# A change to a kernel

A Trainium2 kernel in raw Bass. Each change is traced through the code before it is run; then its result is given, and at the end why.

## The inputs

From the reference program:

~~~python
kernel_name = 'mk_cond_resid_d2_seqx_r4_4d42ba'
~~~

The reference program's inputs, by name, type and shape:

~~~text
x: float32 [32, 256, 256]
cond_1024: float32 [32, 256]
L0_cond_base_up: float32 [256, 256]
L0_cond_base_down: float32 [256, 256]
L0_cond_ln_gamma: float32 [256]
L0_cond_ln_beta: float32 [256]
L0_cond_W1: float32 [256, 256]
L0_cond_bias1: float32 [256]
L0_cond_W2: float32 [256, 8192]
L0_cond_bias2: float32 [8192]
L1_cond_W: float32 [256, 512]
L1_cond_b: float32 [256]
L1_cond_alpha: float32 [256]
~~~

## The kernel

This version passes the check below. Parts that the changes do not touch are left out, as marked.

~~~python
from contextlib import ExitStack
import concourse.bass as bass
from concourse import mybir
F32 = mybir.dt.float32
BF16 = mybir.dt.bfloat16
F16 = mybir.dt.float16
ACT = mybir.ActivationFunctionType
ALU = mybir.AluOpType
AX = mybir.AxisListType
P = 128
EPS = 1e-5
VARIANCE = 6
def build(nc, x, cond, base_up, base_down, gamma, beta, W1, bias1, W2, bias2, W, b, alpha, out):
    B, T, D = x.shape
    C = D // P
    R = W2.shape[1] // (4 * D)
    TB = 512 // B
    NBLK = T // TB
    TOK = B * TB
    BG = P // R
    G = B // BG
    HALF = TOK // 2
    TILE_B = P // TB
    TILES = TOK // P
    assert C == 2 and G == 2 and TILES == 4 and NBLK % 2 == 0 and NBLK >= 6
    with ExitStack() as ctx:
        def sb(name, shape, dt=F32):
            return ctx.enter_context(nc.sbuf_tensor(name, shape, dt))
        def bank(name):
            return ctx.enter_context(nc.psum_tensor(name, [P, 512], F32))
        def sem(name):
            return ctx.enter_context(nc.semaphore(name))
        pre_gate = [[bank(f"pre_gate{p}{m}") for m in range(C)] for p in range(2)]
        mlp = [bank(f"mlp{m}") for m in range(C)]
        rank_ps = bank("rank_ps")
        turn = bank("turn")
        ident = sb("ident", [P, P])
        mask = sb("mask", [P, TILE_B, TB])
        w_nat = sb("w_nat", [P, C, 2 * D])
        wT = sb("wT", [P, 2 * C, D])
        wh_rest = sb("wh_rest", [P, C, D])
        wh_part = sb("wh_part", [P, 3, C, D], BF16)
        down = sb("down", [P, C, D])
        up_nat = sb("up_nat", [P, C, D])
        upT = sb("upT", [P, C, D])
        ones_bf = sb("ones_bf", [P, TOK], BF16)
        b_rows = sb("b_rows", [P, D])
        b_rest = sb("b_rest", [P, D])
        b_hi = sb("b_hi", [P, D], BF16)
# ... lines 50 to 59 stand in the diff
        cond_sq = sb("cond_sq", [B, D])
        cond_n = sb("cond_n", [B, D])
        stat = sb("stat", [B, 8])
        cols = sb("cols", [P, 4, C])
        leak_col = sb("leak_col", [P, C])
        condT = sb("condT", [P, C, B])
        cT = sb("cT", [P, C, B])
        hidT0 = sb("hidT0", [P, C, B])
        x_nat = sb("x_nat", [P, 2, TILES, D])
        xT = sb("xT", [P, 2, C, TOK])
        u_sb = sb("u_sb", [P, G, 2, P])
        v_sb = sb("v_sb", [P, G, 2, P])
        hid = sb("hid", [P, C, TOK])
        zp = sb("zp", [P, 2, C, TB, B, 2])
        h_all = sb("h_all", [P, 2, C, TB, B])
        yT = sb("yT", [P, 2, C, TOK])
        y_nat = sb("y_nat", [P, 2, TILES, D])
        gl = sb("gl", [P, C, B, 2])
        pre = sb("pre", [P, C, B, 2])
        h_hi = sb("h_hi", [P, C, B], F16)
        h_lo = sb("h_lo", [P, C, B], F16)
        s_small, s_w, s_base, s_w1, s_bias2, s_x0 = (sem(n) for n in (
            "small_landed", "w_landed", "base_landed", "w1_landed", "bias2_landed", "cond_landed"))
        s_w2 = [sem(f"w2_landed{j}") for j in range(4)]
        s_zero = sem("zeroed")
# ... lines 85 to 91 stand in the diff
        y_stored = [sem(f"y_stored{p}") for p in range(2)]
        x_turned, x_copied = sem("x_turned"), sem("x_copied")
        y_turned, y_copied = sem("y_turned"), sem("y_copied")
        u_made, u_masked = sem("u_made"), sem("u_masked")
        v_made, v_masked = sem("v_made"), sem("v_masked")
        mid_made, hid_made = sem("mid_made"), sem("hid_made")
        mlp_made, z_made = sem("mlp_made"), sem("z_made")
        y_made = sem("y_made")
        gate_in, gate_out = sem("gate_in"), sem("gate_out")
        pre_made = sem("pre_made")
        hi_made, h_made, lo_made = sem("hi_made"), sem("h_made"), sem("lo_made")
        leaked = sem("leaked")
        def wait(eng, s, value):
            if not isinstance(value, int) or value > 0:
                eng.wait_ge(s, value)
# ... lines 107 to 115 left out
                body(n, n % 2, n // 2, n + 2 < NBLK, n + 1 < NBLK, True)
        block = ctx.enter_context(nc.Block())
        @block.sync
        def _(sp):
            def load_x(n, p):
                for q in range(TILES):
                    sp.dma_start(x_nat[:, p, q, :],
                                 x[q * TILE_B:(q + 1) * TILE_B, bass.ds(n * TB, TB), :]
                                 ).then_inc(x_landed[p], 16)
            def store_y(n, p, half):
# ... lines 126 to 147 stand in the diff
                    load_x(n + 3, 1 - p)
                if back:
                    for half in range(2):
                        wait(sp, y_copied, 4 * (n - 1) + 2 * half + 2)
                        store_y(n - 1, 1 - p, half)
            sp.wait_ge(x_turned, 2)
            load_x(2, 0)
            each_block(sp, body, peeled=4)
            for half in range(2):
                sp.wait_ge(y_copied, 4 * (NBLK - 1) + 2 * half + 2)
                store_y(NBLK - 1, (NBLK - 1) % 2, half)
            for p in range(2):
# ... lines 160 to 173 stand in the diff
                               base=0, pattern=[[-1, P]], channel_multiplier=1).then_inc(s_ident, 1)
            pool.memset(mask[:, :, :], 1.0).then_inc(s_mask, 1)
            pool.wait_ge(s_mask, 1)
            for rows in (slice(0, P // 2), slice(P // 2, P)):
                pool.affine_select(out=mask[rows], in_=mask[rows], compare_op=ALU.is_ge, fill=0.0,
                                   base=0, pattern=[[-R, TILE_B], [0, TB]], channel_multiplier=1).then_inc(s_mask, 1)
            pool.wait_ge(s_mask, 3)
# ... lines 181 to 186 stand in the diff
                if half == 0:
                    pe.wait_ge(x_landed[p], landed(n, p))
                    wait(pe, x_copied, 4 * n)
                    wait(pe, y_copied, 4 * (n - 3))
                else:
                    pe.wait_ge(x_copied, 4 * n + 2)
                for c in range(C):
                    for q in range(2):
                        mm = pe.transpose(turn[:, (2 * c + q) * P:(2 * c + q + 1) * P],
                                          x_nat[:, p, 2 * half + q, c * P:(c + 1) * P], ident[:, :])
                mm.then_inc(x_turned, 1)
            def turn_y(n, p, half):
                pe.wait_ge(y_made, 4 * n + 2 * half + 2)
                if half == 0:
                    pe.wait_ge(x_copied, 4 * min(n + 4, NBLK) if isinstance(n, int) else 4 * (n + 4))
                else:
                    pe.wait_ge(y_copied, 4 * n + 2)
                for q in range(2):
                    for c in range(C):
                        t0 = (2 * half + q) * P
                        mm = pe.transpose(turn[:, (2 * q + c) * P:(2 * q + c + 1) * P],
                                          yT[:, p, c, t0:t0 + P], ident[:, :])
                mm.then_inc(y_turned, 1)
# ... lines 210 to 218 stand in the diff
                    mm.then_inc(made, 1)
# ... lines 220 to 249 stand in the diff
                base(upT, hid[:, :, :], m, k, halves)
            def up_adapter(n, m):
                pe.wait_ge(v_masked, 4 * (n + 1))
                for g in range(G):
                    mm = pe.matmul(mlp[m][:, g * HALF:(g + 1) * HALF], a1T[:, g, m * P:(m + 1) * P],
                                   v_sb[:, g, :, :].rearrange("p j t -> p (j t)"), start=False, stop=(g == G - 1), skip_group_check=True)
                mm.then_inc(mlp_made, 1)
            def gate_bias(n, p, m):
# ... lines 258 to 292 stand in the diff
                    project_hid(n + 1, 0)
                if mid and s == 1:
                    project_hid(n + 1, 1)
                    up_base(n + 1, 0, 0, (0,))
                if mid and s == 2:
                    up_base(n + 1, 0, 0, (1,))
                    up_base(n + 1, 0, 1)
                if front and s == 3:
                    turn_x(n + 2, p, 1)
                if mid and s == 3:
                    up_base(n + 1, 1, 0)
                if mid and s == 4:
                    up_base(n + 1, 1, 1)
                    gate_bias(n + 1, q, 0)
                if mid and s == 5:
                    up_adapter(n + 1, 0)
                    gate_bias(n + 1, q, 1)
                if mid and s == 6:
                    up_adapter(n + 1, 1)
                if front and s == 7:
                    project_x(n + 2, p, 0)
                    project_x(n + 2, p, 1)
                if back and s == 8:
                    turn_y(n - 1, q, 0)
                if front and s == 8:
                    down_base(n + 2, p, 0, 0)
                if front and s == 9:
                    down_base(n + 2, p, 0, 1)
                if front and s == 10:
                    down_adapter(n + 2, 0)
                    down_base(n + 2, p, 1, 0, (0,))
                if back and s == 11:
                    turn_y(n - 1, q, 1)
                if front and s == 11:
                    down_base(n + 2, p, 1, 0, (1,))
                    down_base(n + 2, p, 1, 1, (0,))
                if front and s == 12:
                    down_base(n + 2, p, 1, 1, (1,))
                    down_adapter(n + 2, 1)
                if mid and s == 13:
                    gate_z(n + 1, q, 0, 0)
                    gate_z(n + 1, q, 1, 0, (0,))
                if mid and s == 14:
                    gate_z(n + 1, q, 1, 0, (1,))
                    gate_z(n + 1, q, 0, 1, (0,))
                if mid and s == 15:
                    gate_z(n + 1, q, 0, 1, (1,))
                    gate_z(n + 1, q, 1, 1)
            def step(n, p, s):
                if not (isinstance(n, int) and n == 0 and s == 0):
                    done = 2 * (TB * n + s) - 2
                    for k in range(C):
                        pe.wait_ge(hi_made, done + k + 1)
                        for m in range(C):
                            for w in range(3):
                                pe.matmul(pre_gate[p][m][:, s * B:(s + 1) * B],
                                          wh_part[:, w, k, m * P:(m + 1) * P], h_hi[:, k, :],
                                          start=False, stop=False, skip_group_check=True)
                    for k in range(C):
                        pe.wait_ge(lo_made, done + k + 1)
                        for m in range(C):
                            for w in range(2):
                                mm = pe.matmul(pre_gate[p][m][:, s * B:(s + 1) * B],
                                               wh_part[:, w, k, m * P:(m + 1) * P], h_lo[:, k, :],
                                               start=False, stop=(k == C - 1 and w == 1),
                                               skip_group_check=True)
                            if k == C - 1:
                                mm.then_inc(gate_in, 1)
            def turned(dst, src, n_in=P):
                pe.transpose(dst, src, ident[0:n_in, 0:n_in]).then_inc(s_prep_pe, 1)
# ... lines 363 to 431 stand in the diff
                    side_work(s, n, p, front, mid, back)
            each_block(nc.tensor, body)
            turn_y(NBLK - 1, (NBLK - 1) % 2, 0)
            turn_y(NBLK - 1, (NBLK - 1) % 2, 1)
        @block.scalar
        def _(act):
            def copy_x(n, p, half, c):
                if c == 0:
                    act.wait_ge(x_turned, 2 * n + half + 1)
                    wait(act, z_made, 4 * (n - 1))
                act.activation(xT[:, p, c, half * HALF:(half + 1) * HALF],
                               turn[:, c * HALF:(c + 1) * HALF], ACT.Copy).then_inc(x_copied, 1)
            def copy_y(n, p, half, q):
                if q == 0:
                    act.wait_ge(y_turned, 2 * n + half + 1)
                    if half == 0:
# ... lines 448 to 458 stand in the diff
                for c in range(C):
                    act.wait_ge(gate_in, t2 + c + 1)
                    act.activation(gl[:, c, :, 0], pre_gate[p][c][:, s * B:(s + 1) * B],
                                   ACT.Tanh, scale=0.5).then_inc(gate_out, 1)
                for c in range(C):
                    act.wait_ge(pre_made, t2 + c + 1)
                    act.activation(h_hi[:, c, :], pre[:, c, :, 1], ACT.Tanh).then_inc(hi_made, 1)
                    act.activation(h_all[:, p, c, s, :], pre[:, c, :, 1], ACT.Tanh).then_inc(h_made, 1)
            def side_work(s, n, p, front, mid, back):
                q = 1 - p
                if front and s in (1, 2):
                    copy_x(n + 2, p, 0, s - 1)
                if front and s in (4, 5):
                    copy_x(n + 2, p, 1, s - 4)
                if back and s in (9, 10):
                    copy_y(n - 1, q, 0, s - 9)
                if front and s in (11, 12):
                    gelu_piece(n + 2, 0, s - 11)
                if back and s in (12, 13):
# ... lines 478 to 497 stand in the diff
                    step(n, p, s)
                    side_work(s, n, p, front, mid, back)
            each_block(nc.scalar, body)
            for half in range(2):
                for q in range(2):
                    copy_y(NBLK - 1, (NBLK - 1) % 2, half, q)
        @block.vector
        def _(dve):
            def mask_piece(n, made, masked, dst, g, j):
                if g == 0 and j == 0:
                    dve.wait_ge(made, n + 1)
                rows = slice(j * P // 2, (j + 1) * P // 2)
                dve.tensor_tensor(dst[rows, g, j, :], rank_ps[rows, g * P:(g + 1) * P],
                                  mask[rows, :, :].rearrange("p b s -> p (b s)"), ALU.mult).then_inc(masked, 1)
            def y_piece(n, p, g, c):
                if g == 0 and c == 0:
                    dve.wait_ge(h_made, 2 * TB * (n + 1))
                    wait(dve, y_turned, 2 * (n - 1))
                bs = slice(g * BG, (g + 1) * BG)
                dve.scalar_tensor_tensor(
                    yT[:, p, c, g * HALF:(g + 1) * HALF].rearrange("p (b s) -> p b s", b=BG),
                    zp[:, p, c, :, bs, 1].rearrange("p s b -> p b s"), 2.0,
                    h_all[:, p, c, :, bs].rearrange("p s b -> p b s"), ALU.mult, ALU.add).then_inc(y_made, 1)
            def z_piece(n, p, m, g):
                if g == 0:
                    dve.wait_ge(mlp_made, 2 * n + m + 1)
                    if m == 0:
                        wait(dve, y_made, 4 * (n - 1))
                c0 = g * HALF
                dve.scalar_tensor_tensor(
                    zp[:, p, m, :, g * BG:(g + 1) * BG, 1].rearrange("p s b -> p b s"),
                    mlp[m][:, c0:c0 + HALF].rearrange("p (b s) -> p b s", b=BG), 0.5,
                    xT[:, p, m, c0:c0 + HALF].rearrange("p (b s) -> p b s", b=BG),
                    ALU.mult, ALU.add).then_inc(z_made, 1)
            def leak_h(c, state, p, s):
                dve.scalar_tensor_tensor(gl[:, c, :, 1], state, leak_col[:, c:c + 1],
                                         zp[:, p, c, s, :, 1], ALU.mult, ALU.add).then_inc(leaked, 1)
            def step(n, p, s, front, mid, back):
                t = TB * n + s
                for c in range(C):
                    dve.wait_ge(gate_out, 2 * t + c + 1)
                    dve.wait_ge(leaked, 2 * t + c + 1)
                    dve.tensor_tensor_scan(pre[:, c, :, :].rearrange("p b j -> p (b j)"),
                                           zp[:, p, c, s, :, :].rearrange("p b j -> p (b j)"),
                                           gl[:, c, :, :].rearrange("p b j -> p (b j)"),
                                           0.0, ALU.mult, ALU.add).then_inc(pre_made, 1)
# ... lines 544 to 548 left out
                if not (isinstance(n, int) and t == T - 1):
                    if s == TB - 1:
                        dve.wait_ge(z_made, 4 * (n + 2))
                    for c in range(C):
                        leak_h(c, h_all[:, p, c, s, :], *((p, s + 1) if s < TB - 1 else (1 - p, 0)))
            def side_work(s, n, p, front, mid, back):
                q = 1 - p
                if back and s in (0, 1):
                    y_piece(n - 1, q, 0, s)
                if mid and s in (2, 3):
                    for j in range(2):
                        mask_piece(n + 1, v_made, v_masked, v_sb, s - 2, j)
                if back and s in (4, 5):
                    y_piece(n - 1, q, 1, s - 4)
                if mid and s in (6, 7):
                    z_piece(n + 1, q, 0, s - 6)
                if mid and s in (8, 9):
                    z_piece(n + 1, q, 1, s - 8)
            def late_side_work(s, n, p, front):
                if front and s in (8, 9):
                    for j in range(2):
                        mask_piece(n + 2, u_made, u_masked, u_sb, s - 8, j)
            chain = [0]
            def link(ins):
                chain[0] += 1
                ins.then_inc(s_dve, 1)
                dve.wait_ge(s_dve, chain[0])
            dve.memset(b_rows[:, :], 0.0).then_inc(s_zero, 1)
            dve.wait_ge(s_x0, 16)
            link(dve.tensor_reduce(stat[:, 0:1], cond_sb[:, :], AX.X, ALU.add))
            link(dve.tensor_scalar(stat[:, 1:2], stat[:, 0:1], 1.0 / D, None, ALU.mult))
            link(dve.tensor_scalar(cond_n[:, :], cond_sb[:, :], stat[:, 1:2], None, ALU.subtract))
            link(dve.tensor_tensor(cond_sq[:, :], cond_n[:, :], cond_n[:, :], ALU.mult))
            link(dve.tensor_reduce(stat[:, 5:6], cond_sq[:, :], AX.X, ALU.add))
            link(dve.tensor_scalar(stat[:, 2:3], stat[:, 5:6], 1.0 / D, EPS, ALU.mult, ALU.add))
            dve.wait_ge(s_act, 1)
            link(dve.reciprocal(stat[:, 4:5], stat[:, 3:4]))
# ... lines 586 to 607 stand in the diff
            link(dve.tensor_copy(wh_part[:, 1, :, :], wh_rest[:, :, :]))
            link(dve.tensor_tensor(wh_part[:, 2, :, :], wh_rest[:, :, :], wh_part[:, 1, :, :], ALU.subtract))
            link(dve.memset(b_part[:, :], 0.0))
            link(dve.tensor_copy(b_hi[:, :], b_rows[:, :]))
            link(dve.tensor_tensor(b_rest[:, :], b_rows[:, :], b_hi[:, :], ALU.subtract))
            link(dve.tensor_copy(b_mid[:, :], b_rest[:, :]))
# ... lines 614 to 651 stand in the diff
                    late_side_work(s, n, p, front)
            each_block(nc.vector, body)
            for g in range(G):
                for c in range(C):
                    y_piece(NBLK - 1, (NBLK - 1) % 2, g, c)
_INS = ["x", "cond_1024", "L0_cond_base_up", "L0_cond_base_down", "L0_cond_ln_gamma", "L0_cond_ln_beta",
        "L0_cond_W1", "L0_cond_bias1", "L0_cond_W2", "L0_cond_bias2", "L1_cond_W", "L1_cond_b",
        "L1_cond_alpha"]
def kernel(**inputs):
# ... lines 661 to 674 left out
~~~

## The check

Each version is built for the chip and then run in the instruction-level simulator with its race detector on. The run must end, and the outputs must be finite and agree with the reference within bounds. A version can fail by a data race, a semaphore race, a deadlock, NaN or inf, wrong values, a read of memory that it has not written, or a refusal by the build. The simulator fills memory that was never written with NaN and refuses most reads of bytes that still belong to an earlier tile.

## Change 1, to the kernel above

~~~diff
--- before.py
+++ after.py
@@ -50,10 +50,10 @@
         b_mid = sb("b_mid", [P, D], BF16)
         b_part = sb("b_part", [P, D], BF16)
         w1 = sb("w1", [P, C, D])
-        w2 = sb("w2", [P, C, 4, D * R])
-        bias2_sb = sb("bias2_sb", [P, D * R])
-        w_all = sb("w_all", [P, D * R])
-        adapt = sb("adapt", [P, 4, C, G, BG, R])
+        w2 = sb("w2", [P, 2, 2, C, 4, P * R // 2])
+        biasT = sb("biasT", [P, 4, C, R])
+        w_all = sb("w_all", [P, 2, P * R])
+        adapt = sb("adapt", [P, 4, C, B, R])
         a1T = sb("a1T", [P, G, D])
         b2T = sb("b2T", [P, G, D])
         cond_sb = sb("cond_sb", [B, D])
@@ -85,7 +85,10 @@
         s_ident, s_mask = sem("ident_ready"), sem("mask_ready")
         s_dve, s_act = sem("dve_chain"), sem("act_chain")
         s_prep_pe, s_prep_ev = sem("prep_matmul"), sem("prep_evacuated")
-        s_wgen, s_wev = sem("adapters_made"), sem("adapters_copied")
+        s_wgen, s_wcopy = sem("adapters_made"), sem("adapters_copied")
+        s_wturn, s_adapt = sem("adapters_turned"), sem("adapters_ready")
+        s_rows_ps, s_rows = sem("adapter_rows_turned"), sem("adapter_rows_ready")
+        s_pairs = sem("pairs_cleared")
         s_normed = sem("conditioning_normed")
         s_hid0 = sem("adapter_hidden_ready")
         x_landed = [sem(f"x_landed{p}") for p in range(2)]
@@ -126,22 +129,19 @@
                 for q in (2 * half, 2 * half + 1):
                     sp.dma_start(out[q * TILE_B:(q + 1) * TILE_B, bass.ds(n * TB, TB), :],
                                  y_nat[:, p, q, :]).then_inc(y_stored[p], 16)
+            def load_w2(stage, piece):
+                view = W2.rearrange("(k p) (t g j n) -> k t j p g n", p=P, t=2, g=4, j=2)
+                for k in range(C):
+                    sp.dma_start(w2[:, stage, piece, k, :, :], view[k, 1 - stage, piece]
+                                 ).then_inc(s_w2[2 * stage + piece], 16)
             sp.dma_start(cond_sb[:, :], cond).then_inc(s_x0, 16)
-            for i, v in enumerate((gamma, beta, bias1, alpha)):
-                sp.dma_start(cols[:, i, :], v.rearrange("(c p) -> p c", p=P),
-                             allow_slow_non_contiguous=True).then_inc(s_small, 16)
-            sp.wait_ge(s_zero, 1)
-            for i in range(3):
-                sp.dma_start(b_rows[32 * i:32 * i + 1, :], b.rearrange("(a d) -> a d", a=1)).then_inc(s_small, 16)
             sp.dma_start(w1[:, :, :], W1.rearrange("(c p) n -> p c n", p=P)).then_inc(s_w1, 16)
-            w2_v = W2.rearrange("(c p) (q n) -> p c q n", p=P, q=4)
-            for j in range(4):
-                for c in range(C):
-                    sp.dma_start(w2[:, c, :, j * 512:(j + 1) * 512],
-                                 w2_v[:, c, :, j * 512:(j + 1) * 512]).then_inc(s_w2[j], 16)
-                if j == 1:
-                    load_x(0, 0)
+            load_x(0, 0)
+            load_w2(0, 0)
+            load_w2(0, 1)
             load_x(1, 1)
+            load_w2(1, 0)
+            load_w2(1, 1)
             def body(n, p, i, front, mid, back):
                 if not isinstance(n, int) or n + 3 < NBLK:
                     sp.wait_ge(x_turned, 2 * (n + 2))
@@ -160,14 +160,9 @@
                 sp.wait_ge(y_stored[p], 16 * TILES * NBLK // 2)
         @block.gpsimd
         def _(pool):
-            for c in range(C):
-                pool.dma_start(w_nat[:, c, :], W[c * P:(c + 1) * P, :]).then_inc(s_w, 16)
+            pool.dma_start(w_nat[:, :, :], W.rearrange("(c p) n -> p c n", p=P)).then_inc(s_w, 16)
+            pool.dma_start(up_nat[:, :, :], base_up.rearrange("(c p) n -> p c n", p=P)).then_inc(s_base, 16)
             pool.dma_start(down[:, :, :], base_down.rearrange("(c p) n -> p c n", p=P)).then_inc(s_base, 16)
-            pool.dma_start(up_nat[:, :, :], base_up.rearrange("(c p) n -> p c n", p=P)).then_inc(s_base, 16)
-            bias2_v = bias2.rearrange("(q o n) -> q o n", q=4, o=1)
-            for q in range(4):
-                pool.dma_start(bias2_sb[q * B:(q + 1) * B, :],
-                               bias2_v[q].broadcast_to([B, D * R])).then_inc(s_bias2, 16)
             pool.memset(ident[:, :], 0.0).then_inc(s_ident, 1)
             pool.wait_ge(s_ident, 1)
             pool.affine_select(out=ident[:, :], in_=ident[:, :], compare_op=ALU.not_equal, fill=1.0,
@@ -181,6 +176,8 @@
             for rows in (slice(0, P // 2), slice(P // 2, P)):
                 pool.affine_select(out=mask[rows], in_=mask[rows], compare_op=ALU.is_ge, fill=0.0,
                                    base=R - 1, pattern=[[R, TILE_B], [0, TB]], channel_multiplier=-1).then_inc(s_mask, 1)
+            pool.wait_ge(s_mask, 5)
+            pool.memset(zp[:, :, :, :, :, 0].rearrange("p a c s b -> p (a c s b)"), 0.0).then_inc(s_pairs, 1)
         @block.tensor
         def _(pe):
             def turn_x(n, p, half):
@@ -210,9 +207,9 @@
             def project(q, src, g, made):
                 for k in range(C):
                     for j in range(2):
-                        t0 = (2 * g + j) * P
+                        t0, b0 = (2 * g + j) * P, (2 * g + j) * TILE_B
                         mm = pe.matmul(rank_ps[j * P // 2:(j + 1) * P // 2, g * P:(g + 1) * P],
-                                       adapt[:, q, k, g, j * TILE_B:(j + 1) * TILE_B, :]
+                                       adapt[:, q, k, b0:b0 + TILE_B, :]
                                        .rearrange("p b r -> p (b r)"),
                                        src[:, k, t0:t0 + P], start=(k == 0), stop=(k == C - 1))
                 if g == G - 1:
@@ -220,30 +217,31 @@
             def project_x(n, p, g):
                 if g == 0:
                     pe.wait_ge(x_copied, 4 * (n + 1))
-                    wait(pe, v_masked, 4 * n)
+                    if not (isinstance(n, int) and n == 1):
+                        wait(pe, v_masked, 4 * n)
                 project(2, xT[:, p, :, :], g, u_made)
             def project_hid(n, g):
                 if g == 0:
                     pe.wait_ge(u_masked, 4 * (n + 1))
                     pe.wait_ge(hid_made, 4 * (n + 1))
                 project(1, hid[:, :, :], g, v_made)
-            def base(weights, src, m, k, halves):
+            def base(weights, src, m, k, halves, banks=mlp):
                 if len(halves) == 2:
-                    pe.matmul(mlp[m][:, :], weights[:, k, m * P:(m + 1) * P], src[:, k, :],
+                    pe.matmul(banks[m][:, :], weights[:, k, m * P:(m + 1) * P], src[:, k, :],
                               start=(k == 0), stop=False, skip_group_check=True)
                 else:
                     c0 = halves[0] * HALF
-                    pe.matmul(mlp[m][:, c0:c0 + HALF], weights[:, k, m * P:(m + 1) * P],
+                    pe.matmul(banks[m][:, c0:c0 + HALF], weights[:, k, m * P:(m + 1) * P],
                               src[:, k, c0:c0 + HALF], start=(k == 0 and c0 == 0), stop=False,
                               skip_group_check=True)
-            def down_base(n, p, m, k, halves=(0, 1)):
-                if k == 0 and 0 in halves:
+            def down_base(n, p, m, k, halves=(0, 1), banks=mlp):
+                if k == 0 and 0 in halves and banks is mlp:
                     wait(pe, z_made, 4 * (n - 1) + 2 * (m + 1))
-                base(down, xT[:, p, :, :], m, k, halves)
-            def down_adapter(n, m):
+                base(down, xT[:, p, :, :], m, k, halves, banks)
+            def down_adapter(n, m, banks=mlp):
                 pe.wait_ge(u_masked, 4 * (n + 1))
                 for g in range(G):
-                    mm = pe.matmul(mlp[m][:, g * HALF:(g + 1) * HALF], b2T[:, g, m * P:(m + 1) * P],
+                    mm = pe.matmul(banks[m][:, g * HALF:(g + 1) * HALF], b2T[:, g, m * P:(m + 1) * P],
                                    u_sb[:, g, :, :].rearrange("p j t -> p (j t)"), start=False, stop=(g == G - 1), skip_group_check=True)
                 mm.then_inc(mid_made, 1)
             def up_base(n, m, k, halves=(0, 1)):
@@ -258,35 +256,16 @@
                 wait(pe, gate_out, 2 * TB * (n - 1))
                 pe.matmul(pre_gate[p][m][:, :], b_part[:, m * P:(m + 1) * P], ones_bf[:, :],
                           start=True, stop=False, skip_group_check=True)
-            def gate_z(n, p, m, k, halves=(0, 1)):
+            def gate_z(n, p, m, k, halves=(0, 1), stop=False):
                 pe.wait_ge(z_made, 4 * n + 2 * (k + 1))
                 s0, s1 = halves[0] * TB // 2, (halves[-1] + 1) * TB // 2
-                pe.matmul(pre_gate[p][m][:, s0 * B:s1 * B], wT[:, C + k, m * P:(m + 1) * P],
-                          zp[:, p, k, s0:s1, :, 1].rearrange("p s b -> p (s b)"),
-                          start=False, stop=False, skip_group_check=True)
-            def first_half(n, p):
-                turn_x(n, p, 0)
-                turn_x(n, p, 1)
-                for g in range(G):
-                    project_x(n, p, g)
-                for m in range(C):
-                    for k in range(C):
-                        down_base(n, p, m, k)
-                    down_adapter(n, m)
-            def second_half(n, p):
-                for g in range(G):
-                    project_hid(n, g)
-                for m in range(C):
-                    for k in range(C):
-                        up_base(n, m, k)
-                    up_adapter(n, m)
-                for m in range(C):
-                    gate_bias(n, p, m)
-                for k in range(C):
-                    for m in range(C):
-                        gate_z(n, p, m, k)
+                return pe.matmul(pre_gate[p][m][:, s0 * B:s1 * B], wT[:, C + k, m * P:(m + 1) * P],
+                                 zp[:, p, k, s0:s1, :, 1].rearrange("p s b -> p (s b)"),
+                                 start=False, stop=stop, skip_group_check=True)
             def side_work(s, n, p, front, mid, back):
                 q = 1 - p
+                if not back and s in (0, 1, 2, 3):
+                    gate_z(0, 0, s % 2, s // 2, (1,))
                 if front and s == 0:
                     turn_x(n + 2, p, 0)
                 if mid and s == 0:
@@ -363,69 +342,104 @@
             pe.wait_ge(s_ident, 2)
             pe.wait_ge(s_normed, 1)
             for c in range(C):
-                turned(turn[:, c * B:(c + 1) * B], cond_sb[:, c * P:(c + 1) * P], B)
+                turned(rank_ps[:, c * B:(c + 1) * B], cond_sb[:, c * P:(c + 1) * P], B)
             for c in range(C):
-                turned(turn[:, (C + c) * B:(C + c + 1) * B], cond_n[:, c * P:(c + 1) * P], B)
+                turned(rank_ps[:, (C + c) * B:(C + c + 1) * B], cond_n[:, c * P:(c + 1) * P], B)
+            pe.wait_ge(s_w, 16)
+            for i in range(2 * C):
+                for j in range(C):
+                    c0 = ((i % 2) * C + j) * P
+                    mm = pe.transpose(pre_gate[1][i // 2][:, c0:c0 + P],
+                                      w_nat[:, j, i * P:(i + 1) * P], ident[:, :])
+                if i % 2:
+                    mm.then_inc(s_prep_pe, 1)
             pe.wait_ge(s_w1, 16)
             pe.wait_ge(s_prep_ev, 1)
             for m in range(C):
                 for k in range(C):
-                    mm = pe.matmul(mlp[0][:, m * B:(m + 1) * B], w1[:, k, m * P:(m + 1) * P], cT[:, k, :],
+                    mm = pe.matmul(mlp[1][:, m * B:(m + 1) * B], w1[:, k, m * P:(m + 1) * P], cT[:, k, :],
                                    start=(k == 0), stop=(k == C - 1))
             mm.then_inc(s_prep_pe, 1)
-            pe.wait_ge(s_w, 16 * C)
-            for i in range(2 * C):
-                bnk = (mlp[1], rank_ps)[i // 2]
-                for j in range(C):
-                    c0 = ((i % 2) * C + j) * P
-                    mm = pe.transpose(bnk[:, c0:c0 + P], w_nat[:, j, i * P:(i + 1) * P], ident[:, :])
-                if i % 2:
-                    mm.then_inc(s_prep_pe, 1)
+            turn_x(0, 0, 0)
             pe.wait_ge(s_base, 32)
-            pe.wait_ge(s_prep_ev, 1)
             for i in range(C):
                 for j in range(C):
-                    mm = pe.transpose(turn[:, (i * C + j) * P:(i * C + j + 1) * P],
+                    mm = pe.transpose(mlp[0][:, (i * C + j) * P:(i * C + j + 1) * P],
                                       up_nat[:, j, i * P:(i + 1) * P], ident[:, :])
             mm.then_inc(s_prep_pe, 1)
-            pe.wait_ge(s_hid0, 1)
-            pe.wait_ge(s_prep_ev, 3)
-            wbank = [mlp[0], mlp[1], rank_ps, pre_gate[0][0]]
-            for j in range(4):
-                pe.wait_ge(s_w2[j], 16 * C)
+            turn_x(0, 0, 1)
+            def make_adapters(stage, piece):
                 for k in range(C):
-                    for q in range(4):
-                        mm = pe.matmul(wbank[j][q * B:(q + 1) * B, :], hidT0[:, k, :],
-                                       w2[:, k, q, j * 512:(j + 1) * 512],
-                                       start=(k == 0), stop=(k == C - 1), tile_position=(0, q * B))
+                    pe.wait_ge(s_w2[2 * stage + piece], 16 * (k + 1))
+                    for g in range(4):
+                        mm = pe.matmul(pre_gate[0][piece][g * B:(g + 1) * B, :], hidT0[:, k, :],
+                                       w2[:, stage, piece, k, g, :],
+                                       start=(k == 0), stop=(k == C - 1), tile_position=(0, g * B))
                 mm.then_inc(s_wgen, 1)
-            tb = [turn, pre_gate[0][1], pre_gate[1][0], pre_gate[1][1]]
-            pe.wait_ge(s_prep_ev, 4)
-            for c in range(C):
-                pe.wait_ge(s_wev, 2 * (c + 1))
-                wv = w_all[:, :].rearrange("p (d r) -> p d r", r=R)
+            def turn_adapters(stage, banks):
+                pe.wait_ge(s_wcopy, 4 * (stage + 1))
+                wv = w_all[:, stage, :].rearrange("p (d r) -> p d r", r=R)
                 for rh in range(2):
                     for r in range(4):
-                        mm = pe.transpose(tb[2 * c + rh][:, r * P:(r + 1) * P],
-                                          wv[:, c * P:(c + 1) * P, 4 * rh + r], ident[:, :])
-                    mm.then_inc(s_wgen, 1)
-            pe.wait_ge(s_wev, 4 + 16)
-            for i, (q, bnk) in enumerate(((0, mlp[0]), (3, mlp[1]))):
+                        mm = pe.transpose(banks[rh][:, r * P:(r + 1) * P], wv[:, :, 4 * rh + r], ident[:, :])
+                    mm.then_inc(s_wturn, 1)
+            def turn_rows(stage, q, bnk):
+                pe.wait_ge(s_adapt, 2 * (stage + 1))
                 for g in range(G):
                     for c in range(C):
                         c0 = (g * C + c) * P
                         mm = pe.transpose(bnk[:, c0:c0 + P],
-                                          adapt[:, q, c, g, :, :].rearrange("p b r -> p (b r)"), ident[:, :])
-                mm.then_inc(s_wgen, 1)
-            pe.wait_ge(s_wev, 4 + 16 + 2)
-            first_half(0, 0)
-            second_half(0, 0)
+                                          adapt[:, q, c, g * BG:(g + 1) * BG, :].rearrange("p b r -> p (b r)"),
+                                          ident[:, :])
+                mm.then_inc(s_rows_ps, 1)
+            pe.wait_ge(s_hid0, 1)
+            make_adapters(0, 0)
+            pe.wait_ge(s_prep_ev, 4)
+            pe.wait_ge(x_copied, 4)
             for m in range(C):
                 for k in range(C):
-                    mm = pe.matmul(pre_gate[0][m][:, 0:B], wT[:, k, m * P:(m + 1) * P], condT[:, k, :],
-                                   start=False, stop=(k == C - 1), skip_group_check=True)
-                mm.then_inc(gate_in, 1)
-            first_half(1, 1)
+                    down_base(0, 0, m, k)
+            turn_x(1, 1, 0)
+            make_adapters(0, 1)
+            turn_adapters(0, pre_gate[1])
+            turn_x(1, 1, 1)
+            turn_rows(0, 3, pre_gate[0][0])
+            for g in range(G):
+                project_x(0, 0, g)
+            pe.wait_ge(s_rows, 1)
+            for m in range(C):
+                down_adapter(0, m)
+            for g in range(G):
+                project_x(1, 1, g)
+            for m in range(C):
+                for k in range(C):
+                    down_base(1, 1, m, k, banks=pre_gate[1])
+                down_adapter(1, m, banks=pre_gate[1])
+            make_adapters(1, 0)
+            pe.wait_ge(hid_made, 4)
+            for m in range(C):
+                for k in range(C):
+                    up_base(0, m, k)
+            make_adapters(1, 1)
+            turn_adapters(1, (turn, rank_ps))
+            pe.wait_ge(s_adapt, 4)
+            for g in range(G):
+                project_hid(0, g)
+            turn_rows(1, 0, pre_gate[0][1])
+            pe.wait_ge(s_rows, 2)
+            for m in range(C):
+                up_adapter(0, m)
+            for m in range(C):
+                gate_bias(0, 0, m)
+            for m in range(C):
+                for k in range(C):
+                    pe.matmul(pre_gate[0][m][:, 0:B], wT[:, k, m * P:(m + 1) * P], condT[:, k, :],
+                              start=False, stop=False, skip_group_check=True)
+            for k in range(C):
+                for m in range(C):
+                    mm = gate_z(0, 0, m, k, (0,), stop=(k == C - 1))
+                    if k == C - 1:
+                        mm.then_inc(gate_in, 1)
             def body(n, p, i, front, mid, back):
                 for s in range(TB):
                     step(n, p, s)
@@ -448,11 +462,11 @@
                         wait(act, y_stored[p], 8 * TILES * (n - p))
                 act.activation(y_nat[:, p, 2 * half + q, :], turn[:, q * D:(q + 1) * D],
                                ACT.Copy).then_inc(y_copied, 1)
-            def gelu_piece(n, m, half):
+            def gelu_piece(n, m, half, banks=mlp):
                 if half == 0:
                     act.wait_ge(mid_made, 2 * n + m + 1)
                 c0 = half * HALF
-                act.activation(hid[:, m, c0:c0 + HALF], mlp[m][:, c0:c0 + HALF],
+                act.activation(hid[:, m, c0:c0 + HALF], banks[m][:, c0:c0 + HALF],
                                ACT.Gelu).then_inc(hid_made, 1)
             def step(n, p, s):
                 t2 = 2 * (TB * n + s)
@@ -478,20 +492,45 @@
                     copy_y(n - 1, q, 1, s - 12)
                 if front and s in (13, 14):
                     gelu_piece(n + 2, 1, s - 13)
+            for i, v in enumerate((gamma, beta, bias1, alpha)):
+                nc.scalar.dma_start(cols[:, i, :], v.rearrange("(c p) -> p c", p=P),
+                                    allow_slow_non_contiguous=True).then_inc(s_small, 16)
+            act.wait_ge(s_zero, 1)
+            for i in range(3):
+                nc.scalar.dma_start(b_rows[32 * i:32 * i + 1, :],
+                                    b.rearrange("(a d) -> a d", a=1)).then_inc(s_small, 16)
+            nc.scalar.dma_start(biasT[:, :, :, :], bias2.rearrange("(q c p r) -> p q c r", q=4, c=C, p=P)
+                                ).then_inc(s_bias2, 16)
             act.wait_ge(s_dve, VARIANCE)
             act.activation(stat[:, 3:4], stat[:, 2:3], ACT.Sqrt).then_inc(s_act, 1)
-            act.wait_ge(s_prep_pe, 5)
-            for m in range(C):
-                last = act.activation(hidT0[:, m, :], mlp[0][:, m * B:(m + 1) * B], ACT.Gelu,
+            act.wait_ge(s_prep_pe, 7)
+            act.wait_ge(s_small, 16 * 7)
+            for m in range(C):
+                last = act.activation(hidT0[:, m, :], mlp[1][:, m * B:(m + 1) * B], ACT.Gelu,
                                       bias=cols[:, 2, m:m + 1])
             last.then_inc(s_hid0, 1)
-            for n in range(2):
+            def copy_adapters(stage, piece):
+                act.wait_ge(s_wgen, 2 * stage + piece + 1)
+                act.activation(w_all[:, stage, piece * 512:piece * 512 + 256], pre_gate[0][piece][:, 0:256],
+                               ACT.Copy).then_inc(s_wcopy, 1)
+            for half in range(2):
+                for c in range(C):
+                    copy_x(0, 0, half, c)
+            copy_adapters(0, 0)
+            for c in range(C):
+                copy_x(1, 1, 0, c)
+            copy_adapters(0, 1)
+            for c in range(C):
+                copy_x(1, 1, 1, c)
+            for m in range(C):
                 for half in range(2):
-                    for c in range(C):
-                        copy_x(n, n, half, c)
-                for m in range(C):
-                    for half in range(2):
-                        gelu_piece(n, m, half)
+                    gelu_piece(0, m, half)
+            copy_adapters(1, 0)
+            copy_adapters(1, 1)
+            act.wait_ge(v_made, 1)
+            for m in range(C):
+                for half in range(2):
+                    gelu_piece(1, m, half, pre_gate[1])
             def body(n, p, i, front, mid, back):
                 wait(act, y_made, 4 * (n - 1))
                 for s in range(TB):
@@ -586,22 +625,21 @@
             dve.tensor_scalar(cond_n[:, :], cond_n[:, :], stat[:, 4:5], None, ALU.mult).then_inc(s_normed, 1)
             dve.wait_ge(s_small, 16 * 7)
             dve.wait_ge(s_prep_pe, 4)
-            dve.tensor_copy(condT[:, :, :].rearrange("p c b -> p (c b)"), turn[:, 0:C * B])
+            dve.tensor_copy(condT[:, :, :].rearrange("p c b -> p (c b)"), rank_ps[:, 0:C * B])
             for c in range(C):
-                last = dve.tensor_scalar(cT[:, c, :], turn[:, (C + c) * B:(C + c + 1) * B],
+                last = dve.tensor_scalar(cT[:, c, :], rank_ps[:, (C + c) * B:(C + c + 1) * B],
                                          cols[:, 0, c:c + 1], cols[:, 1, c:c + 1], ALU.mult, ALU.add)
             last.then_inc(s_prep_ev, 1)
             link(dve.memset(ones_bf[:, :], 1.0))
             link(dve.memset(u_sb[:, :, :, :].rearrange("p g j t -> p (g j t)"), 0.0))
             link(dve.memset(v_sb[:, :, :, :].rearrange("p g j t -> p (g j t)"), 0.0))
-            link(dve.memset(zp[:, :, :, :, :, :].rearrange("p a c s b j -> p (a c s b j)"), 0.0))
             link(dve.tensor_scalar(leak_col[:, :], cols[:, 3, :], -1.0, 1.0, ALU.mult, ALU.add))
-            dve.wait_ge(s_prep_pe, 7)
-            dve.tensor_copy(wT[:, 0:C, :].rearrange("p c n -> p (c n)"), mlp[1][:, :]).then_inc(s_prep_ev, 1)
-            dve.tensor_scalar(wT[:, C:2 * C, :].rearrange("p c n -> p (c n)"), rank_ps[:, :], 2.0, None,
+            dve.wait_ge(s_prep_pe, 6)
+            dve.tensor_copy(wT[:, 0:C, :].rearrange("p c n -> p (c n)"), pre_gate[1][0][:, :]).then_inc(s_prep_ev, 1)
+            dve.tensor_scalar(wT[:, C:2 * C, :].rearrange("p c n -> p (c n)"), pre_gate[1][1][:, :], 2.0, None,
                               ALU.mult).then_inc(s_prep_ev, 1)
             dve.wait_ge(s_prep_pe, 8)
-            dve.tensor_copy(upT[:, :, :].rearrange("p c n -> p (c n)"), turn[:, :]).then_inc(s_prep_ev, 1)
+            dve.tensor_copy(upT[:, :, :].rearrange("p c n -> p (c n)"), mlp[0][:, :]).then_inc(s_prep_ev, 1)
             dve.wait_ge(s_prep_ev, 2)
             link(dve.tensor_copy(wh_part[:, 0, :, :], wT[:, 0:C, :]))
             link(dve.tensor_tensor(wh_rest[:, :, :], wT[:, 0:C, :], wh_part[:, 0, :, :], ALU.subtract))
@@ -614,38 +652,47 @@
             link(dve.tensor_copy(b_part[0:1, :], b_hi[0:1, :]))
             link(dve.tensor_copy(b_part[32:33, :], b_mid[32:33, :]))
             link(dve.tensor_tensor(b_part[64:65, :], b_rest[64:65, :], b_mid[64:65, :], ALU.subtract))
-            dve.wait_ge(s_bias2, 16 * 4)
-            wbank = [mlp[0], mlp[1], rank_ps, pre_gate[0][0]]
-            for j in range(4):
-                dve.wait_ge(s_wgen, j + 1)
-                dve.tensor_tensor(w_all[:, j * 512:(j + 1) * 512], wbank[j][:, :],
-                                  bias2_sb[:, j * 512:(j + 1) * 512], ALU.add).then_inc(s_wev, 1)
-            tb = [turn, pre_gate[0][1], pre_gate[1][0], pre_gate[1][1]]
-            for c in range(C):
+            def copy_adapters(stage, piece):
+                dve.wait_ge(s_wgen, 2 * stage + piece + 1)
+                dve.tensor_copy(w_all[:, stage, piece * 512 + 256:(piece + 1) * 512],
+                                pre_gate[0][piece][:, 256:512]).then_inc(s_wcopy, 1)
+            def add_bias2(stage, banks):
+                q0 = 2 - 2 * stage
                 for rh in range(2):
-                    dve.wait_ge(s_wgen, 5 + 2 * c + rh)
-                    for q in range(4):
-                        src = tb[2 * c + rh][:, :].rearrange("p (r q g b) -> p q r g b", r=4, q=4, g=G)[:, q]
-                        dst = adapt[:, q, c, :, :, 4 * rh:4 * rh + 4].rearrange("p g b r -> p r g b")
-                        dve.tensor_copy(dst, src).then_inc(s_wev, 1)
-            for i, (dst, bnk) in enumerate(((a1T, mlp[0]), (b2T, mlp[1]))):
-                dve.wait_ge(s_wgen, 9 + i)
-                dve.tensor_copy(dst[:, :, :].rearrange("p g n -> p (g n)"), bnk[:, :]).then_inc(s_wev, 1)
+                    dve.wait_ge(s_wturn, 2 * stage + rh + 1)
+                    r0 = 4 * rh
+                    dve.tensor_tensor(
+                        adapt[:, q0:q0 + 2, :, :, r0:r0 + 4].rearrange("p q c b r -> p (q c) b r"),
+                        banks[rh][:, :].rearrange("p (r e b) -> p e b r", r=4, b=B),
+                        biasT[:, q0:q0 + 2, :, r0:r0 + 4].rearrange("p q c (o r) -> p (q c) o r", o=1)
+                        .broadcast_to([P, 2 * C, B, 4]), ALU.add).then_inc(s_adapt, 1)
+            def copy_rows(stage, dst, bnk):
+                dve.wait_ge(s_rows_ps, stage + 1)
+                dve.tensor_copy(dst[:, :, :].rearrange("p g n -> p (g n)"), bnk[:, :]).then_inc(s_rows, 1)
+            copy_adapters(0, 0)
+            copy_adapters(0, 1)
+            dve.wait_ge(s_bias2, 16)
+            add_bias2(0, pre_gate[1])
+            copy_rows(0, b2T, pre_gate[0][0])
             dve.wait_ge(s_mask, 5)
             for n in range(2):
                 for g in range(G):
                     for j in range(2):
                         mask_piece(n, u_made, u_masked, u_sb, g, j)
-                if n == 0:
-                    for g in range(G):
-                        for j in range(2):
-                            mask_piece(n, v_made, v_masked, v_sb, g, j)
-                    for m in range(C):
-                        for g in range(G):
-                            z_piece(n, n, m, g)
-                    dve.wait_ge(z_made, 4)
-                    for c in range(C):
-                        leak_h(c, condT[:, c, :], 0, 0)
+            copy_adapters(1, 0)
+            copy_adapters(1, 1)
+            add_bias2(1, (turn, rank_ps))
+            for g in range(G):
+                for j in range(2):
+                    mask_piece(0, v_made, v_masked, v_sb, g, j)
+            copy_rows(1, a1T, pre_gate[0][1])
+            for m in range(C):
+                for g in range(G):
+                    z_piece(0, 0, m, g)
+            dve.wait_ge(s_pairs, 1)
+            dve.wait_ge(z_made, 4)
+            for c in range(C):
+                leak_h(c, condT[:, c, :], 0, 0)
             def body(n, p, i, front, mid, back):
                 for s in range(TB):
                     step(n, p, s, front, mid, back)
~~~

### Trace

1. The diff, in order.
- Buffers: `w2` becomes [P,2,2,C,4,512], `biasT` replaces `bias2_sb`, `w_all` gets a stage axis, and `adapt` is [P,4,C,B,R].
- Semaphores: `s_wcopy`, `s_wturn`, `s_adapt`, `s_rows_ps`, `s_rows`, `s_pairs` arrive and `s_wev` goes.
- SP: `load_w2(stage, piece)` issues one DMA per k on `s_w2[2*stage+piece]`. Small loads move to ACT.
- Pool: single W load; `zp[..., 0]` cleared under `s_pairs`.
- PE: `project` indexing, a conditional `v_masked`, a `banks` argument, half-block `gate_z` for block 0, and a reordered prologue.
- ACT: DMAs, `copy_adapters` on columns 0:256, `gelu_piece` with banks.
- DVE: reads from `rank_ps`/`pre_gate[1]`, `copy_adapters` on columns 256:512, `add_bias2`, `copy_rows`.

2. Sizes. Four groups of B rows fill 128 partitions, so B=32, BG=16, R=8, TB=16, TOK=512, HALF=256. The new `w2` is 2·2·2·4·512·4 = 65536 bytes per partition, the old 2·4·2048·4 = 65536. `bias2_sb` (8192 bytes) shrinks to 256, so space does not grow.

3. Does the W2 view select the right columns? 8192 = t2·g4·j2·n512. The original order is q4, c2, d128, r8, so t=q//2, g=(q%2, c), and (j,n)=(d,r). Stage 0 takes t=1, which is q=2,3, and `q0 = 2 - 2 * stage` is 2. Transposed columns are r·128+e·32+b, matching `(r e b)`. `biasT` holds [q,c,r] per d. Values agree. The `add_bias2` operands are [P,4,32,4], with one PSUM input, fp32.

4. Prologue counts on `s_prep_pe`: condition turns give 4, W turns 5 and 6, the W1 product 7, up turns 8. DVE waits 4, 6, 8 and ACT waits 7. `s_prep_ev` is 1 for cT, 2 and 3 for wT, 4 for upT; PE waits 1 and then 4 before `down_base` overwrites `mlp[0]`. `mlp[1]` is freed by `s_hid0`. These close.

5. Can the reordering deadlock? PE `turn_x(0,0,1)` needs `x_copied` 2; ACT supplies it after `s_prep_pe` 7, already issued. PE `turn_adapters(0)` needs `s_wcopy` 4: ACT gives 2 after `turn_x(1,1,0)`, DVE gives 2. `turn_x(1,1,1)` precedes the projection that needs `x_copied` 8. Stage 1 needs `s_wcopy` 8, which comes after gelu 0 on ACT and u masks on DVE; both have inputs issued earlier. `act.wait_ge(v_made, 1)` follows ACT's last stage-1 copy, so there is no cycle.

6. Can the two incrementers of `s_wcopy` mix stages? Stage 1 copies wait `s_wgen` 3, produced after PE passed `s_wcopy` 4. Closed.

7. The W2 wait. `load_w2` issues for k=0 and k=1 back to back, each `.then_inc(s_w2[2 * stage + piece], 16)`, with no wait between them. PE runs `pe.wait_ge(s_w2[2 * stage + piece], 16 * (k + 1))`, so k=0 waits 16 and k=1 waits 32. Formerly the wait was `16 * C`, the full total of both transfers. Is 16 proof that k=0 landed? Each of up to 16 DMA engines adds 1 as its share lands. The Trainium skill's DMA page states that completion is not FIFO per issuing engine, and that with two DMAs in flight on one semaphore a wait for the first multiple can pass on the second's early completions. For example, 12 from k=0 and 4 from k=1 make 16 while four engines' shares of `w2[:, 0, 0, 0, :, :]` are absent.

8. Is anything else closing that gap? Before `make_adapters(0, 0)` PE waits `s_w`, `s_w1`, `s_hid0`, `s_base`, x transfers and engine semaphores. `x_landed[0]` concerns an earlier `load_x(0, 0)`, and `x_landed[1]` is awaited only afterwards. So the k=0 wait is met by differing increments. The same holds for all four `s_w2` semaphores. `s_base` waits 32, `s_small` 112, `s_w` 16 from one DMA, `s_bias2` 16 from one DMA: those are full totals.

9. Bank sharing. After `s_wgen` 1 ACT reads `pre_gate[0][0][:, 0:256]` and DVE `[:, 256:512]`, nothing ordering them. The Trainium skill's PSUM page counts two reads by different engines in one bank and quadrant as a collision. This is a second fault on the chip, later in time than step 7, of a kind a byte-overlap check would not see.

10. Deferred `gate_z`. At n=0, s=0 PE writes `pre_gate[0][0]` columns 256:512 just after raising `gate_in`; ACT reads columns 0:32 of that bank. The bytes are disjoint, the bank is shared, and again no wait separates them. Step 8 needs these columns and s=0..3 issue all four products; values are right.

11. Skipped waits. `down_base(1, ..., banks=pre_gate[1])` drops the `z_made` wait; `up_base(1, 0, 0)` at s=1 would overwrite `mlp[0]`, but the prologue `gate_z` with k=1 waited `z_made` 4. `pre_gate[1]` is rewritten by `gate_bias(1, ...)` after `project_hid(1, 0)` waited `hid_made` 8. `rank_ps` for `project_x(1)` is guarded by `u_masked` 4. All close.

12. `zp`: Pool clears lane 0 and DVE writes lane 1, disjoint words; `dve.wait_ge(s_pairs, 1)` precedes every scan. Lane 1 is written by `z_piece` before its readers.

13. Weighing. Data mapping, counts and liveness hold. The earliest fault is the partial wait of 16 on a semaphore shared by two DMAs in flight, present on every schedule as an ambiguous wait. The bank sharings of steps 9 and 10 come after it. The forecast is a semaphore race at `make_adapters(0, 0)`, with a bank conflict as the next candidate.

Verdict before the run: it fails with a semaphore race (chance of passing: 22 in 100).

### Result

The version failed with a semaphore race.

~~~text
SemaphoreRace: PE (I-314) waits for semaphore $106 w2_landed0 >= 16, which can be met by SP (I-58) (incremented it to 16) and also by SP (I-59) (incremented it to 32): on hardware the wait may pass after either.
~~~

## Trying a fix

Step 7 found this fault: the message's PE wait on `w2_landed0` >= 16 is the k=0 wait of `make_adapters(0, 0)`, and SP's I-58 and I-59 are the two DMAs of `load_w2(0, 0)`. The repair here waits for their full 32, on all four semaphores.

~~~diff
--- before.py
+++ after.py
@@ -370,6 +370,6 @@
             turn_x(0, 0, 1)
             def make_adapters(stage, piece):
+                pe.wait_ge(s_w2[2 * stage + piece], 16 * C)
                 for k in range(C):
-                    pe.wait_ge(s_w2[2 * stage + piece], 16 * (k + 1))
                     for g in range(4):
                         mm = pe.matmul(pre_gate[0][piece][g * B:(g + 1) * B, :], hidT0[:, k, :],
~~~

Each `s_w2` semaphore receives exactly two increments of 16, so 32 can be met only when both transfers have landed. No `load_w2` transfer waits on the adapters, so the later wait adds no cycle. What remains is a fault hidden so far: the bank sharing of steps 9 and 10, or the interleaved `zp` lanes written by Pool and DVE. Their bytes are disjoint, so a pass is the likelier outcome. Chance of passing: 85 in 100.

The patched version failed with a data race.

~~~text
PsumBankConflict: PSUM bank conflict (core 0): DVE READ(pre_gate00) and the earlier Activation READ(pre_gate00) both use PSUM bank 0, partitions 0-31, and nothing orders them: the earlier instruction is Activation instruction #16 and engine DVE is only synchronized with Activation instructions through #13. Two engines may not access one 2048-byte PSUM bank within the same 32-partition quadrant at the same time, reads included and whether or not their bytes overlap (here partitions 0-127 on Activation and 0-127 on DVE): the bank is one single-ported RAM per partition and the hardware does not arbitrate. On trn2 the NEFF runs to completion and NRT reports TRAINIUM_NC_ERROR_TYPE_PSUM_COLLISION (NRT_EXEC_COMPLETED_WITH_ERR, code 1004), a colliding read can return corrupted data and a colliding Activation or DVE write is mostly dropped; measured for every pairing of a PE write, an Activation read or write and a DVE read or write in one block, clean across quadrants and across banks. Order the two with a semaphore wait, or put them on different banks. (neuron-cc's scheduler fences such pai
~~~

### A second try, on top of the first

The first fault is gone, and the bank sharing it hid now shows. After one `s_wgen` value, Activation reads columns 0:256 and DVE columns 256:512 of one bank in `copy_adapters`; the cut message names `pre_gate00`, with DVE synchronized only through Activation #13, not #16. The change's column split set this off. Giving each engine a whole bank, piece 0 to Activation and piece 1 to DVE, keeps the work shared without a cross wait; each stage then makes two `s_wcopy` increments. The same slip stands in the deferred `gate_z`: PE writes bank `s % 2` while Activation may read it for step s. It needs `gate_out` at 2 * (s + 1), which Activation reaches without later PE work.

~~~diff
--- before.py
+++ after.py
@@ -266,4 +266,5 @@
                 q = 1 - p
                 if not back and s in (0, 1, 2, 3):
+                    pe.wait_ge(gate_out, 2 * (s + 1))
                     gate_z(0, 0, s % 2, s // 2, (1,))
                 if front and s == 0:
@@ -378,5 +379,5 @@
                 mm.then_inc(s_wgen, 1)
             def turn_adapters(stage, banks):
-                pe.wait_ge(s_wcopy, 4 * (stage + 1))
+                pe.wait_ge(s_wcopy, 2 * (stage + 1))
                 wv = w_all[:, stage, :].rearrange("p (d r) -> p d r", r=R)
                 for rh in range(2):
@@ -512,5 +513,5 @@
             def copy_adapters(stage, piece):
                 act.wait_ge(s_wgen, 2 * stage + piece + 1)
-                act.activation(w_all[:, stage, piece * 512:piece * 512 + 256], pre_gate[0][piece][:, 0:256],
+                act.activation(w_all[:, stage, piece * 512:(piece + 1) * 512], pre_gate[0][piece][:, :],
                                ACT.Copy).then_inc(s_wcopy, 1)
             for half in range(2):
@@ -520,5 +521,4 @@
             for c in range(C):
                 copy_x(1, 1, 0, c)
-            copy_adapters(0, 1)
             for c in range(C):
                 copy_x(1, 1, 1, c)
@@ -527,5 +527,4 @@
                     gelu_piece(0, m, half)
             copy_adapters(1, 0)
-            copy_adapters(1, 1)
             act.wait_ge(v_made, 1)
             for m in range(C):
@@ -655,6 +654,6 @@
             def copy_adapters(stage, piece):
                 dve.wait_ge(s_wgen, 2 * stage + piece + 1)
-                dve.tensor_copy(w_all[:, stage, piece * 512 + 256:(piece + 1) * 512],
-                                pre_gate[0][piece][:, 256:512]).then_inc(s_wcopy, 1)
+                dve.tensor_copy(w_all[:, stage, piece * 512:(piece + 1) * 512],
+                                pre_gate[0][piece][:, :]).then_inc(s_wcopy, 1)
             def add_bias2(stage, banks):
                 q0 = 2 - 2 * stage
@@ -670,5 +669,4 @@
                 dve.wait_ge(s_rows_ps, stage + 1)
                 dve.tensor_copy(dst[:, :, :].rearrange("p g n -> p (g n)"), bnk[:, :]).then_inc(s_rows, 1)
-            copy_adapters(0, 0)
             copy_adapters(0, 1)
             dve.wait_ge(s_bias2, 16)
@@ -680,5 +678,4 @@
                     for j in range(2):
                         mask_piece(n, u_made, u_masked, u_sb, g, j)
-            copy_adapters(1, 0)
             copy_adapters(1, 1)
             add_bias2(1, (turn, rank_ps))
~~~

The two adapter pieces lie in different banks, so the copies no longer meet, and PE's waits for 2 and 4 count one copy from each engine per stage. Stage 1 copies still follow PE's first wait. The `gate_out` wait closes the deferred writes, and the next step's reads wait for later `gate_in` increments. The other prologue banks change hands behind waits. A left-out line or an unseen bank pairing is the remaining risk, judged small. Chance of passing: 85 in 100.

The patched version passed the check.

The pass bears out the patches together; no run tested the `gate_out` wait alone, and the patched version was not run on a chip. All the faults are cured, with more order than needed: k=0's matmuls wait for k=1's load, and at even s PE also waits for the other bank's tanh. A semaphore per k at `s_w2` would regain the first overlap. The column split goes. The first try's "Their bytes are disjoint" was no ground to expect a pass: the bank and quadrant decide.

## Why change 1 failed

For a wait for at least a count, an increment that the wait did not count is safe when it is ordered after the wait or after the increments that were counted. The k=1 transfer is ordered after neither. By the Trainium skill's DMA page a chip would be harmed too (not run): the matmul could read shares of `w2` that have not landed. Before the change PE waited for the full `16 * C`, so every increment was counted.

The second rule is about PSUM banks. The message puts the unit of exclusion at the bank and 32-partition quadrant, two reads included, so disjoint columns protect nothing. Before the change DVE alone read the adapter banks, and the `gate_z` products of block 0 all preceded its first `gate_in`. The order of PE and the tanh reads in step 10 rests on the same rule, though no message named it.

The trace in hindsight. The forecast was right. Step 7 decided it, by setting the wait `16 * (k + 1)` against two unordered DMAs on one semaphore; step 8 ruled out any other ordering. The second run then confirmed step 9, and step 13 had put that sharing next. Step 9's remark on what "a byte-overlap check would not see" does not describe this checker, which tracks banks. Step 10 was mended in the same patch before any message named it, so the runs neither confirm nor refute it. The patched version has neither sharing: ACT copies all of `pre_gate[0][0]` and DVE all of `pre_gate[0][1]`, and `pe.wait_ge(gate_out, 2 * (s + 1))` stands before the deferred `gate_z`, giving 2, 4, 6, 8 for s=0..3.

To carry over. When a wait for the total of several DMAs on one semaphore is split into partial waits, check that each partial count can be reached only by the transfer it stands for; two unordered DMAs need a semaphore each, or one wait for their total. When PSUM work is split between engines, split it by bank or by 32-partition quadrant, or order it with a wait: disjoint columns of one bank and quadrant can still collide.
